# A change to a kernel

A Trainium2 kernel in raw Bass. Each change is traced through the code before it is run; then its result is given, and at the end why.

## The inputs

From the reference program:

~~~python
kernel_name = 'mk_metaformer_d4_conv_nchw256_r4_1cf09a'
~~~

The reference program's inputs, by name, type and shape:

~~~text
x: float32 [16, 64, 16, 16]
L0_conv_conv_up_w: float32 [32, 64, 3, 3]
L0_conv_conv_up_b: float32 [32]
L0_conv_centroids: float32 [32, 64]
L0_conv_upfc_w: float32 [64, 2048]
L0_conv_upfc_b: float32 [64]
L0_conv_t1_w: float32 [64, 128, 1, 1]
L0_conv_t1_b: float32 [64]
L0_conv_t2_w: float32 [64, 64, 1, 1]
L0_conv_t2_b: float32 [64]
L0_ffn_attention_mask: float32 [8, 1, 1, 1024]
L0_ffn_wr: float32 [64, 1]
L0_ffn_br: float32 [1]
L0_ffn_w1: float32 [64, 256]
L0_ffn_b1: float32 [256]
L0_ffn_w2: float32 [256, 64]
L0_ffn_b2: float32 [64]
L1_conv_w1: float32 [32, 64]
L1_conv_w2: float32 [64, 32]
L1_conv_w_enc: float32 [1, 64]
L1_conv_b_enc: float32 [1]
L1_ffn_gate_w: float32 [64, 16]
L1_ffn_gate_b: float32 [16]
L1_ffn_w1: float32 [16, 64, 128]
L1_ffn_w2: float32 [16, 64, 128]
L1_ffn_w3: float32 [16, 128, 64]
L2_conv_wq: float32 [128, 64]
L2_conv_wdw: float32 [64, 1, 3, 3]
L2_conv_wpw: float32 [256, 64]
L2_conv_wout: float32 [64, 128]
L2_conv_bout: float32 [64]
L2_ffn_Wr: float32 [64, 8]
L2_ffn_br: float32 [8]
L2_ffn_ln_g: float32 [8, 64]
L2_ffn_ln_b: float32 [8, 64]
L2_ffn_W1: float32 [8, 64, 256]
L2_ffn_b1: float32 [8, 256]
L2_ffn_W2: float32 [8, 256, 64]
L2_ffn_b2: float32 [8, 64]
L3_conv_w: float32 [64, 64, 3, 3]
L3_ffn_Wr: float32 [64, 8]
L3_ffn_br: float32 [8]
L3_ffn_W1: float32 [8, 64, 128]
L3_ffn_b1: float32 [8, 128]
L3_ffn_W2: float32 [8, 128, 64]
L3_ffn_b2: float32 [8, 64]
L3_ffn_gamma: float32 [64]
L3_ffn_beta: float32 [64]
~~~

## The kernel

This version passes the check below. Parts that the changes do not touch are left out, as marked.

~~~python
from contextlib import ExitStack, contextmanager
import concourse.bass as bass
from concourse import mybir
F32 = mybir.dt.float32
F32R = mybir.dt.float32r
I32 = mybir.dt.int32
ALU = mybir.AluOpType
ACT = mybir.ActivationFunctionType
X_AXIS = mybir.AxisListType.X
P = 128
B, C, H, W = 16, 64, 16, 16
PIX = H * W
TOK = B * PIX
NT = TOK // P
G = 4
TG = NT // G
BG = B // G
QG = BG // 2
CHUNK = 512
NCHUNK = TOK // CHUNK
PADW = W + 2
# ... lines 22 to 30 left out
def build(nc, a, out):
    ctx = ExitStack()
    with ctx:
# ... lines 34 to 64 left out
        def signals(*counts):
            made = {}
            for total, names in counts:
                for name in names.split():
                    handle, base = free.pop(0) if free else (sem(name), 0)
                    made[name] = Signal(handle, base)
                    made[name].total = total
            return made
        def retire(made):
            free.extend((x.sem, x.base + x.total) for name, x in made.items() if name[0] != "x")
        ps = ctx.enter_context(nc.psum_tensor("ps", [P, 8, 512], F32))
# ... lines 76 to 80 left out
        X = sb("X", [P, NT, C])
        XIN = sb("XIN", [P, B // 2, PIX])
        U = sb("U", [P, NT, C])
        Y = XIN[:, :, :].rearrange("p q s -> p (q s)").rearrange("p (t c) -> p t c", c=C)
        tok_tmp = [sb(f"tok_tmp{i}", [P, TG, C]) for i in range(2)]
        tok_split = [sb(f"tok_split{i}", [P, TG, 2, C], F32R) for i in range(2)]
# ... lines 87 to 94 left out
        rstd = sb("rstd", [P, NT])
# ... lines 96 to 101 left out
        padded_img = [sb(f"padded_img{i}", [P, BG, PADPIX], F32R) for i in range(2)]
# ... lines 103 to 167 left out
        w12_raw = sb("w12_raw", [P, 2, E1, H1], region="gated")
        w12 = sb("w12", [P, 2, 2, E1, H1], F32R, region="gated")
# ... lines 170 to 178 left out
        hid_buf += [tok_split[i][:, :, :, :].rearrange("p t h c -> p (t h c)").bitcast(F32)[:, j * CHUNK:(j + 1) * CHUNK]
# ... lines 180 to 235 left out
        conv_copy = [sb(f"conv_copy{i}", [P, CHUNK], region="last") for i in range(2)]
# ... lines 237 to 245 left out
        tsum = sb("tsum", [P, B], region="last")
        mean8 = sb("mean8", [P, B], region="last")
        im = [sb(f"im{i}", [B, E3], region="last") for i in range(8)]
        i1 = [sb(f"i1_{i}", [B, 1], region="last") for i in range(4)]
# ... lines 250 to 258 left out
        w1_pick = [sb(f"w1_pick{i}", [P, 2, H3], F32R, region="last") for i in range(8)]
        w2_pick = [sb(f"w2_pick{i}", [P, C], region="last") for i in range(8)]
        gelu_buf = [hid_buf[i // 2][:, (i % 2) * PIX:(i % 2 + 1) * PIX] for i in range(8)]
        sum_copy = [sb(f"sum_copy{i}", [P, PIX], region="last") for i in range(2)]
# ... lines 263 to 283 left out
        vlink, plink = vchain.link, pchain.link
# ... lines 285 to 288 left out
        s = {n: sem(n) for n in "x_in consts xt_ps xt_done".split()}
        w_loaded = {}
        def wdma(eng, key, dst, src):
# ... lines 292 to 294 left out
            with nc.allow_non_contiguous_dma(reason="small weights"):
                eng.dma_start(dst, src).then_inc(w_loaded[key][0], 16)
        def wwait(eng, key):
            eng.wait_ge(w_loaded[key][0], w_loaded[key][1])
# ... lines 299 to 323 left out
        def w0_tensor(pe):
            pe.wait_ge(s["consts"], NCONST)
            wwait(pe, "cu")
# ... lines 327 to 330 left out
            wwait(pe, "t1"); wwait(pe, "t2"); wwait(pe, "cent"); wwait(pe, "fc")
# ... lines 332 to 339 left out
        def w0_vector(dve):
            dve.memset(b_cu[K0:C, :], 0.0).then_inc(s["consts"], 1)
            dve.wait_ge(s_wt, 1)
            src = ps[0:C, 0, 0:9 * K0].rearrange("p (t k) -> p t k", k=K0)
            dve.tensor_copy(w_cu_t[0:C, :, :], src)
            vlink(dve.tensor_copy(w_cu_t[C:P, :, :], src))
# ... lines 346 to 371 left out
        def xt_scalar(act):
            for g in range(G):
                act.wait_ge(s["xt_ps"], g + 1)
                act.activation(X[:, g * TG:(g + 1) * TG, :].rearrange("p t c -> p (t c)"), ps[:, 4 + g, :],
                               ACT.Copy).then_inc(s["xt_done"], 1)
        def ln_stats(dve, g, src, ready):
            t0, t1_ = g * TG, (g + 1) * TG
            for t in range(TG):
                last = dve.bn_stats(ST[:, t0 + t, :], src[:, t, :])
# ... lines 381 to 388 left out
        def ln_stats_of(dve, g, x_sem, var_sem, per=1):
            dve.wait_ge(*x_sem(per * (g + 1)))
            ln_stats(dve, g, X[:, g * TG:(g + 1) * TG, :], var_sem)
            dve.wait_ge(*var_sem(g + 1))
        def ln_rstd(pool, g, eps, ready, done):
            t0, t1_ = g * TG, (g + 1) * TG
            pool.wait_ge(*ready(g + 1))
            pool.tensor_tensor(nmean[:, t0:t1_], mean2x[:, t0:t1_], neghalf[:, t0:t1_], ALU.mult)
# ... lines 397 to 405 stand in the diff
            last.then_inc(u_sem.sem, 1)
        STEPS = 6
        def chunk_stats(dve, i, src, ready, step):
            sl = bass.ts(i, 4)
            st = ST[:, sl, :]
            if step < 4:
                last = dve.bn_stats(ST[:, bass.ds(i * 4 + step, 1), :], src[:, bass.ds(i * 4 + step, 1), :])
                if step == 3:
                    vlink(last)
            elif step == 4:
# ... lines 416 to 421 left out
        def chunk_rstd(pool, eps, ready, done):
            with pchain.loop(0, NCHUNK, 2) as i:
# ... lines 424 to 427 left out
                plink(pool.tensor_tensor(rstd[:, sl], vpe[:, sl], neghalf[:, 0:4], ALU.pow))
                pool.tensor_tensor(nmr[:, sl], nmean[:, sl], rstd[:, sl], ALU.mult).then_inc(done.sem, 1)
        def chunk_norm(act, i, rstd_sem, u_sem, src=X, dst=U):
            act.wait_ge(*rstd_sem(i + 1))
            for t in range(4):
                one = bass.ds(i * 4 + t, 1)
                last = act.activation(dst[:, one, :], src[:, one, :], ACT.Identity, bias=nmr[:, one], scale=rstd[:, one])
            last.then_inc(u_sem.sem, 1)
        def chunk_splits(dve, u_sem, fs_sem, ps_sem, groups):
            for g in groups:
                dve.wait_ge(*u_sem(2 * g + 2))
# ... lines 439 to 451 stand in the diff
        def split(dve, us, u, ready):
            vlink(dve.tensor_copy(us[:, :, 0, :], u))
            dve.tensor_tensor(us[:, :, 1, :], u, us[:, :, 0, :].bitcast(F32), ALU.subtract).then_inc(ready.sem, 1)
        def transpose_tiles(pe, us, banks, done):
            for t in range(TG):
                last = pe.transpose(ps[:, banks[t // 4], (t % 4) * P:(t % 4 + 1) * P],
# ... lines 458 to 460 left out
        def to_padded(act, bank, xp, qi, done, extra_wait=None):
            v = ps[:, bank, :].rearrange("p (h r y x) -> p h r y x", h=2, r=2, x=W)
            for half in range(2):
                dst = xp[:, 2 * qi:2 * qi + 2, :].rearrange("p r (y x) -> p r y x", x=PADW)
                last = act.activation(dst[:, :, 1 + half * 8:9 + half * 8, 1:1 + W], v[:, half, :, :, :], ACT.Copy)
            last.then_inc(done.sem, 1)
        sig1 = signals((G, "c0_var c0_rstd c0_rstd2 c0_fs c0_xs c0_lt c0_sub c0_le c0_sa c0_up"),
                       (NCHUNK, "c0_ft_ps c0_ft c0_xt_ps c0_xp c0_cv_ps c0_cv"),
                       (1, "u_sq u_n2 u_sqrt u_tot u_tsq u_upn u_fc u_upv u_v u_vd"),
                       (NCHUNK, "t_h_ps t_h t_hs t_o_ps"), (G, "t_o x1"))
        m = dict(sig1)
        def c0_pool(pool):
            for g in range(G):
# ... lines 474 to 476 left out
                plink(pool.tensor_tensor(n2[:, sl], rstd[:, sl], rstd[:, sl], ALU.mult))
                plink(pool.tensor_tensor(n2b[:, sl], n2[:, sl], var[:, sl], ALU.mult))
                plink(pool.tensor_scalar(n2c[:, sl], n2b[:, sl], float(C), 1e-24, ALU.mult, ALU.max))
                pool.tensor_tensor(rn[:, sl], n2c[:, sl], neghalf[:, sl], ALU.pow).then_inc(m["c0_rstd2"].sem, 1)
        def c0_vector(dve):
            dve.wait_ge(s["consts"], NCONST)
            def stats(g):
                dve.wait_ge(s["xt_done"], g + 1)
                src = X[:, g * TG:(g + 1) * TG, :]
                ln_stats(dve, g, src, m["c0_var"])
            def norm(g):
                sl = slice(g * TG, (g + 1) * TG)
                src = X[:, sl, :]
                xc, us, xs, xn = tok_tmp[g % 2], tok_split[g % 2], unit_split[g % 2], unit_tok[g % 2]
                vlink(ln_center(dve, g, src, xc[:, :, :]))
                dve.wait_ge(*m["c0_rstd"](g + 1))
                vlink(dve.tensor_tensor(U[:, sl, :], xc[:, :, :], bc(rstd[:, sl], C), ALU.mult))
                if g >= 2:
                    dve.wait_ge(*m["c0_ft_ps"](2 * (g - 1)))
                split(dve, us, U[:, sl, :], m["c0_fs"])
# ... lines 497 to 500 left out
                vlink(dve.tensor_tensor(xn[:, :, 0:C], U[:, sl, :], bc(rn[:, sl], C), ALU.mult))
                split(dve, xs, xn[:, :, 0:C], m["c0_xs"])
# ... lines 503 to 523 left out
        def c0_scalar(act):
            act.wait_ge(s["consts"], NCONST)
            wwait(act, "b_cu")
            def move(g):
                for j in range(2):
                    act.wait_ge(*m["c0_ft_ps"](2 * g + j + 1))
                    act.activation(tokT[:, (2 * g + j) * 512:(2 * g + j + 1) * 512], ps[:, j, :], ACT.Copy).then_inc(m["c0_ft"].sem, 1)
# ... lines 531 to 552 left out
        def c0_tensor(pe):
            def first(g):
# ... lines 555 to 559 left out
                transpose_tiles(pe, tok_split[g % 2], (0, 1), m["c0_ft_ps"])
# ... lines 561 to 605 left out
        def u_vector(dve):
# ... lines 607 to 628 left out
            wwait(dve, "b_fc")
# ... lines 630 to 632 left out
            wwait(dve, "b_t1")
# ... lines 634 to 651 left out
        def t_tensor(pe):
            def hidden(j):
# ... lines 654 to 660 left out
                last.then_inc(m["t_h_ps"].sem, 1)
# ... lines 662 to 680 left out
        def t_scalar(act):
            act.wait_ge(*m["u_vd"](1))
            for j in range(NCHUNK):
                act.wait_ge(*m["t_h_ps"](j + 1))
                if j >= 2:
                    act.wait_ge(*m["t_hs"](j - 1))
                for r in range(2):
                    b = 2 * j + r
                    src = ps[:, 2 + j % 2, :].rearrange("p (h r s) -> p h r s", h=2, r=2)[:, :, r, :]
                    dst = mlp_hid[j % 2][:, :].rearrange("p (h r s) -> p h r s", h=2, r=2)[:, :, r, :]
                    last = act.activation(dst, src, ACT.Relu, bias=V[:, b:b + 1])
                last.then_inc(m["t_h"].sem, 1)
        def t_vector(dve):
            wwait(dve, "b_t2")
# ... lines 695 to 701 left out
            def fin(g):
# ... lines 703 to 709 left out
                dve.scalar_tensor_tensor(X[:, sl, :], mlp_out[g % 2][:, :, :], 0.0, X[:, sl, :], ALU.max,
# ... lines 711 to 719 left out
        sig2 = signals((G, "f_var f_rstd f_fs f_xu f_wl f_u f_yb x2"), (NCHUNK, "f_ft_ps f_ft f_y_ps f_y f_yt_ps"),
# ... lines 721 to 723 left out
            wdma(sp, "wr0", wr0[:, :], a["L0_ffn_wr"].rearrange("d o -> o d").to_broadcast([P, C]))
            wdma(sp, "wr0", br0[:, :], a["L0_ffn_br"].unsqueeze(0).to_broadcast([P, 1]))
            for h in range(2):
                wdma(sp, "f1", f1_raw[h * C:(h + 1) * C, :], a["L0_ffn_w1"])
            wdma(sp, "f2", b_f1[:, :], a["L0_ffn_b1"].rearrange("(h p) -> p h", p=P))
            wdma(sp, "f2", f2[:, :, :], a["L0_ffn_w2"].rearrange("(h p) o -> p h o", p=P))
            wdma(sp, "b_f2", b_f2[:, :], a["L0_ffn_b2"].unsqueeze(0).to_broadcast([P, C]))
# ... lines 731 to 744 stand in the diff
            for g in range(G):
                pe.wait_ge(*fs_sem(g + 1))
                if g >= 1:
                    pe.wait_ge(*ft_sem(2 * g))
                else:
                    for sem_, v in first_wait:
                        pe.wait_ge(*sem_(v))
                transpose_tiles(pe, tok_split[g % 2], (0, 1), ps_sem)
                if g >= 1 and then:
                    then(g - 1)
# ... lines 755 to 765 stand in the diff
                for j in (2 * g, 2 * g + 1):
                    act.wait_ge(*ps_sem(j + 1))
                    if sums is None:
                        act.activation(tokT[:, j * CHUNK:(j + 1) * CHUNK], ps[:, j % 2, :], ACT.Copy).then_inc(ft_sem.sem, 1)
                        continue
                    for r in range(2):
                        src, dst = [x.rearrange("p (h r s) -> p r h s", h=2, r=2)[:, r, :, :]
                                    for x in (ps[:, j % 2, :], tokT[:, j * CHUNK:(j + 1) * CHUNK])]
                        last = act.activation(dst, src, ACT.Copy, accum_out=sums[:, 2 * j + r:2 * j + r + 1])
                    last.then_inc(ft_sem.sem, 1)
        def f_pool(pool):
            ln_pool(pool, 1e-5, m["f_var"], m["f_rstd"])
            for g in range(G):
                sl = slice(g * TG, (g + 1) * TG)
# ... lines 780 to 785 stand in the diff
            def extra(g, sl):
                vlink(dve.tensor_tensor(tok_tmp[g % 2][:, :, :], U[:, sl, :], bcm(wr0[:, :], TG), ALU.mult))
                vlink(dve.tensor_reduce(R8[0][:, :], tok_tmp[g % 2][:, :, :], X_AXIS, ALU.add))
# ... lines 789 to 795 stand in the diff
            for i in range((TOPK0 + 1) // 8):
# ... lines 797 to 802 stand in the diff
            dve.wait_ge(*m["f_wm"](1))
            wwait(dve, "b_f2")
            for g in range(G):
                sl = slice(g * TG, (g + 1) * TG)
                dve.wait_ge(*m["f_yt_ps"](2 * g + 2))
                dve.wait_ge(*m["f_u"](g + 1))
                dve.tensor_tensor(Y[:, sl, :], ps[:, YB[g], :].rearrange("p (t c) -> p t c", c=C), bcm(b_f2[:, :], TG),
                                  ALU.add).then_inc(m["f_yb"].sem, 1)
                dve.wait_ge(*m["f_yb"](g + 1))
                vlink(dve.tensor_tensor(Y[:, sl, :], Y[:, sl, :], bc(wm[:, sl], C), ALU.mult))
                dve.tensor_tensor(X[:, sl, :], X[:, sl, :], Y[:, sl, :], ALU.add).then_inc(m["x2"].sem, 1)
                ln_stats_of(dve, g, m["x2"], m["v_var"])
        def f_weights(dve):
            wwait(dve, "f1")
            vlink(dve.tensor_copy(f1[:, 0, :], f1_raw[:, :]))
# ... lines 818 to 824 stand in the diff
                    act.wait_ge(*m["f_h_ps"](2 * j + hc + 1))
                    if j >= 2:
                        act.wait_ge(*m["f_y_ps"](j - 1))
                    act.activation(ffn_hid[j % 2][:, hc, :], ps[:, 2 + hc, :], ACT.Gelu_apprx_tanh,
                                   bias=b_f1[:, hc:hc + 1]).then_inc(m["f_h"].sem, 1)
            def move(j):
                act.wait_ge(*m["f_y_ps"](j + 1))
                if j >= 2:
                    act.wait_ge(*m["f_yt_ps"](j - 1))
                act.activation(ffn_outT[j % 2][:, :], ps[0:C, 4 + j % 2, :], ACT.Copy).then_inc(m["f_y"].sem, 1)
# ... lines 835 to 840 stand in the diff
            ln_tensor(pe, m["f_fs"], m["f_ft_ps"], m["f_ft"], [(m["u_vd"], 1)])
            pe.wait_ge(*m["f_wl"](G))
            for half in range(2):
                last = pe.transpose(ps[0:B, 7, half * P:(half + 1) * P], wl[:, half, :], ident[:, :])
            last.then_inc(m["f_tk_ps"].sem, 1)
            wwait(pe, "f2")
# ... lines 847 to 849 left out
            def hidden(j):
                pe.wait_ge(*m["f_ft"](j + 1))
# ... lines 852 to 865 left out
            def back(j):
                pe.wait_ge(*m["f_y"](j + 1))
                if j == 6:
                    pe.wait_ge(*m["f_yb"](1))
# ... lines 870 to 874 left out
            for j in range(NCHUNK + 1):
# ... lines 876 to 878 left out
                    outp(j)
                if j == 5:
                    pe.wait_ge(*m["f_mask"](1))
                    for half in range(2):
                        last = pe.transpose(ps[:, 7, half * B:(half + 1) * B], tk[:, half * P:(half + 1) * P], ident[0:B, 0:B])
                    last.then_inc(m["f_mt_ps"].sem, 1)
# ... lines 885 to 891 stand in the diff
            wdma(sp, "wenc", wenc[:, :], a["L1_conv_w_enc"].rearrange("o c -> c o"))
# ... lines 893 to 902 stand in the diff
            dve.tensor_scalar(pbit[0][:, :], pidx[:, :], 1, None, ALU.bitwise_and)
            vlink(dve.tensor_scalar(pbit[1][:, :], pidx[:, :], 4, None, ALU.logical_shift_right))
            vlink(dve.tensor_scalar(pbit[2][:, :], pbit[1][:, :], 1, None, ALU.bitwise_and))
            scale = 0.5 / (PIX // 4)
            dve.memset(band[:, 0:1], scale)
            dve.tensor_scalar(band[:, 1:2], pbit[0][:, :], 2 * scale, -scale, ALU.mult, ALU.add)
            vlink(dve.tensor_scalar(band[:, 2:3], pbit[2][:, :], 2 * scale, -scale, ALU.mult, ALU.add))
            dve.scalar_tensor_tensor(band[:, 3:4], band[:, 1:2], 1.0 / scale, band[:, 2:3], ALU.mult, ALU.mult).then_inc(m["v_band"].sem, 1)
            wwait(dve, "wenc")
            dve.wait_ge(s["consts"], NCONST)
            dve.tensor_scalar(wencb[:, :], ones[0:C, 0:C], wenc[:, :], None, ALU.mult).then_inc(m["v_band"].sem, 1)
        def v_vector(dve):
# ... lines 915 to 922 stand in the diff
            dve.wait_ge(*m["v_a"](1))
            A = ba[0][:, :, :]
            vlink(dve.tensor_reduce(bs[0][:, :], A, X_AXIS, ALU.max))
            vlink(dve.tensor_tensor(ba[1][:, :, :], A, bc(bs[0][:, :], 4), ALU.is_equal))
            vlink(dve.tensor_tensor(ba[2][:, :, :], ba[1][:, :, :], bcm(rev[0:C, 0:4], B), ALU.mult))
            vlink(dve.tensor_reduce(bs[1][:, :], ba[2][:, :, :], X_AXIS, ALU.max))
            vlink(dve.tensor_tensor(ba[1][:, :, :], ba[2][:, :, :], bc(bs[1][:, :], 4), ALU.is_equal))
            dve.wait_ge(*m["v_ori"](1))
            vlink(dve.tensor_tensor(ba[3][:, :, :], ba[1][:, :, :], o, ALU.mult))
            vlink(dve.tensor_reduce(bs[2][:, :], ba[3][:, :, :], X_AXIS, ALU.add))
            vlink(dve.tensor_tensor(ba[1][:, :, :], o, bc(bs[2][:, :], 4), ALU.subtract))
            vlink(dve.tensor_scalar(ba[2][:, :, :], ba[1][:, :, :], 0.0, None, ALU.max))
# ... lines 935 to 940 stand in the diff
                gate = ps[:, 4 + g, 0:BG * C].rearrange("p (q rc) -> p q rc", q=QG)
                gate = gate.unsqueeze(2).to_broadcast([P, QG, 2, P])
                u4 = U[:, sl, :].rearrange("p (q h r) c -> p q h (r c)", h=2, r=2)
                xc = tok_tmp[g % 2][:, :, :]
                vlink(dve.tensor_tensor(xc.rearrange("p (q h r) c -> p q h (r c)", h=2, r=2), u4, gate, ALU.mult))
                dve.tensor_tensor(X[:, sl, :], X[:, sl, :], xc, ALU.add).then_inc(m["x3"].sem, 1)
# ... lines 947 to 953 stand in the diff
                           bias=b_enc[:, :]).then_inc(m["v_a"].sem, 1)
            act.wait_ge(*m["v_s_ps"](1))
            act.activation(sg[:, :], ps[0:C, 3, 0:B], ACT.Sigmoid).then_inc(m["v_s"].sem, 1)
        def v_tensor(pe):
            wwait(pe, "l1w")
            pe.wait_ge(*m["f_wm"](1))
            pe.transpose(ps[0:C, 7, 64:96], l1w1_raw[:, :], ident[0:C // 2, 0:C // 2])
            pe.transpose(ps[0:C // 2, 7, 128:192], l1w2_raw[:, :], ident[0:C, 0:C]).then_inc(m["v_w_ps"].sem, 1)
            pe.wait_ge(*m["v_band"](2))
# ... lines 963 to 969 stand in the diff
            last.then_inc(m["v_ori_ps"].sem, 1)
            pe.wait_ge(*m["v_ori"](1))
            pe.matmul(ps[0:C, 1, 0:C], wencb[:, :], ori[:, :, :].rearrange("p b k -> p (b k)"), start=True,
                      stop=True).then_inc(m["v_lg_ps"].sem, 1)
            pe.wait_ge(*m["v_w"](1))
            pe.wait_ge(*m["v_y"](1))
# ... lines 976 to 981 left out
            for b in range(B):
                last = pe.matmul(ps[:, 4 + b // BG, (b % BG) * C:(b % BG + 1) * C], sg[:, b:b + 1].to_broadcast([C, P]),
                                 ident[0:C, 0:C], start=True, stop=True)
                if b % BG == BG - 1:
                    last.then_inc(m["v_sb_ps"].sem, 1)
# ... lines 987 to 1002 left out
        def router_logits(dve, mm, ne, bias, bank, rescale=None):
# ... lines 1004 to 1042 left out
        def router_move(act, mm):
            for j in range(NCHUNK):
                act.wait_ge(*mm["dt_ps"](j + 1))
                act.activation(dispT[:, j * CHUNK:(j + 1) * CHUNK], ps[:, 4 + j % 4, :], ACT.Copy).then_inc(mm["dt"].sem, 1)
        N1 = NCHUNK * E1
        retire(sig2)
        e1 = signals((G, "var rstd fs xu ds"), (G, "lg_ps"), (1, "sub exp"), (NCHUNK, "ft_ps ft dt_ps dt x"), (N1, "act h_ps h2_ps d_ps"),
                     (2 + N1, "m1 hid"), (8 + N1, "o_ps"), (1 + NCHUNK, "oc t_ps ta"))
        prep = signals((1, "filled emptied bias_ps bias att"), (E2, "hi lo"))
        s_w12 = sem("w12_split")
        s_w12h = sem("w12_hi")
        s_gw = sem("gw_split")
        s_sel = sem("sel_ready")
        def e1_sync(sp):
# ... lines 1057 to 1059 left out
            for h in range(2):
                for k, nm in enumerate(("L1_ffn_w1", "L1_ffn_w2")):
                    wdma(sp, "w12", w12_raw[h * C:(h + 1) * C, k, :, :], a[nm].rearrange("e d h -> d e h"))
            wdma(sp, "w3", w3[:, :, :], a["L1_ffn_w3"].rearrange("e h o -> h e o"))
        def e1_weights_vector(dve):
            dve.wait_ge(s["consts"], NCONST)
            dve.memset(disp_split[0][:, :, :].bitcast(F32), 0.0)
            dve.memset(disp_split[1][:, :, :].bitcast(F32), 0.0)
            vlink(dve.tensor_tensor(self32[:, :], ident[:, 0:E1], ident[:, 32:32 + E1], ALU.add))
            dve.tensor_copy(sel[:, :], self32[:, :]).then_inc(s_sel, 1)
# ... lines 1070 to 1087 stand in the diff
                pool.tensor_tensor(w1_6[:, 1, e, :], w1_whole[:, 1, e, :], w1_6[:, 0, e, :].bitcast(F32),
                                   ALU.subtract).then_inc(prep["lo"].sem, 1)
        def experts_finish(dve, mm, i):
            dve.wait_ge(*mm["t_ps"](i + 2))
            dve.tensor_reduce(out_sum[:, :, :], ps[:, 7, :].rearrange("p (t h c) -> p t c h", h=2, c=C), X_AXIS,
                              ALU.add).then_inc(mm["ta"].sem, 1)
            dve.wait_ge(*mm["ta"](i + 2))
            xs = X[:, bass.ts(i, 4), :]
# ... lines 1096 to 1100 left out
        def prep_tensor(pe, e):
            if e == 1:
                wwait(pe, "datt")
                wwait(pe, "e2s")
# ... lines 1105 to 1112 left out
            if e == 10:
                pe.wait_ge(*prep["emptied"](1))
                wwait(pe, "e2w1")
# ... lines 1116 to 1160 left out
        def prep_scalar(act, e):
            if e >= 8:
                f = e - 8
                if f == 0:
                    act.wait_ge(*prep["emptied"](1))
                    wwait(act, "e2w1")
                act.activation(w1_whole[:, 1, f, :], w1_raw[:, f, :], ACT.Copy, scale=lng[:, f:f + 1])
# ... lines 1168 to 1174 stand in the diff
            dve.sem_inc(mm["hid"].sem, 2)
            dve.sem_inc(mm["ta"].sem, 1)
            def gate(i, e):
                dve.wait_ge(*mm["act"](i * E1 + (e + 1)))
                dve.wait_ge(*mm["h2_ps"](i * E1 + (e + 1)))
                dve.wait_ge(*mm["o_ps"](i * E1 + (e + 1)))
                dve.tensor_tensor(hid_buf[e % 8][:, :], act_buf[e % 2][:, :], ps[:, 2 + e % 2, :], ALU.mult).then_inc(mm["m1"].sem, 1)
# ... lines 1182 to 1185 left out
            def chunk(i, prev):
                for e in range(E1):
# ... lines 1188 to 1196 left out
                    if 6 < e <= 6 + STEPS and prev is not None:
                        chunk_stats(dve, prev, X, m["d_var"], e - 7)
            chunk(0, None)
            with vchain.loop(1, NCHUNK, 3) as i:
                chunk(i, i - 1)
            weigh(NCHUNK - 1, E1 - 1)
            dve.wait_ge(*mm["o_ps"](N1 + 8))
            chunk_splits(dve, m["d_u"], m["d_fs"], m["d_ft_ps"], (0, 1))
            experts_finish(dve, mm, NCHUNK - 1)
            for step in range(STEPS):
# ... lines 1207 to 1213 stand in the diff
            def chunk(i, prev):
                for e in range(E1):
                    act.wait_ge(*mm["h_ps"](i * E1 + (e + 1)))
                    act.wait_ge(*mm["m1"](i * E1 + (e + 1)))
                    act.activation(act_buf[e % 2][:, :], ps[:, e % 2, :], ACT.Silu).then_inc(mm["act"].sem, 1)
                    if prev is None:
                        prep_scalar(act, e)
# ... lines 1221 to 1224 left out
            def move(i):
                act.wait_ge(*mm["o_ps"](i * E1 + (E1 + 8)))
                act.wait_ge(*mm["t_ps"](i + 1))
                act.activation(out_copy[:, :], ps[:, 6, :], ACT.Copy).then_inc(mm["oc"].sem, 1)
# ... lines 1229 to 1233 left out
        def e1_tensor(pe):
            mm = e1
            pe.wait_ge(s_gw, 1)
            pe.wait_ge(*m["x3"](G))
            ln_tensor(pe, mm["fs"], mm["ft_ps"], mm["ft"], then=lambda g: router_tensor(pe, g, gw2, E1, 6, mm["lg_ps"]))
            def hidden(i, e):
                pe.wait_ge(*mm["m1"](i * E1 + (e + 1)))
                for k in range(2):
                    for part in range(2):
                        last = pe.matmul(ps[:, 2 * k + e % 2, :], w12[:, part, k, e, :], tokT[:, bass.ts(i, CHUNK)],
# ... lines 1244 to 1250 left out
            wwait(pe, "w3")
            pe.wait_ge(*mm["dt"](NCHUNK))
            pe.sem_inc(mm["o_ps"].sem, 8)
            pe.sem_inc(mm["t_ps"].sem, 1)
# ... lines 1255 to 1295 left out
        retire(sig3)
        sig5 = signals((G, "d_fs d_qe d_qn d_y x5"), (3, "d_hm"), (1, "d_cw"),
# ... lines 1298 to 1318 left out
        def quantise(dve, step):
            if step == 0:
                wwait(dve, "cw")
# ... lines 1322 to 1324 left out
            if step == 1:
# ... lines 1326 to 1330 left out
            if step == 2:
# ... lines 1332 to 1335 left out
            if step == 3:
# ... lines 1337 to 1339 left out
            if step == 4:
# ... lines 1341 to 1343 left out
            if step == 5:
# ... lines 1345 to 1347 left out
            if step == 6:
                vlink(dve.tensor_scalar(cw_q1, cw_q[:, :], 7.0, -7.0, ALU.min, ALU.max))
                vlink(dve.tensor_scalar(cw_q[:, :], cw_q1, amax[3][:, :], None, ALU.mult))
            if step == 7:
                vlink(dve.tensor_tensor(cw_q1, cw_q[:, :], cw_raw, ALU.subtract))
                dve.tensor_tensor(cw_q[:, :], cw_raw, cw_q1, ALU.add).then_inc(m["d_cw"].sem, 1)
        def second_stats(dve, g):
            ln_norm_vector(dve, g, e2["rstd"], e2["xu"])
            ln_stats(dve, g, U[:, g * TG:(g + 1) * TG, :], e2["var2"])
            dve.wait_ge(*e2["var2"](g + 1))
        def d_vector(dve):
# ... lines 1359 to 1402 left out
            for g in range(G):
# ... lines 1404 to 1408 left out
                dve.tensor_tensor(X[:, sl, :], X[:, sl, :], tok_tmp[g % 2][:, :, :], ALU.add).then_inc(m["x5"].sem, 1)
# ... lines 1410 to 1413 left out
        def d_scalar(act):
            def padded(g):
                if g >= 2:
                    act.wait_ge(*m["d_cv_ps"](2 * (g - 1)))
                for j in range(2):
                    act.wait_ge(*m["d_ft_ps"](2 * g + j + 1))
                    act.activation(tokT[:, (2 * g + j) * CHUNK:(2 * g + j + 1) * CHUNK], ps[:, j, :], ACT.Copy)
# ... lines 1421 to 1427 left out
            def q_move(g):
                for j in range(2):
                    act.wait_ge(*m["d_qt_ps"](2 * g + j + 1))
                    act.activation(q_T[:, (2 * g + j) * CHUNK:(2 * g + j + 1) * CHUNK], ps[:, j, :], ACT.Copy).then_inc(m["d_qt"].sem, 1)
            def kd(j):
# ... lines 1433 to 1435 left out
                act.activation(kv_in[j % 2][:, :], ps[:, 4, :], ACT.Copy).then_inc(m["d_kd"].sem, 1)
            def kexp(j):
# ... lines 1438 to 1440 left out
                act.activation(v_tok[j % 2][:, :, :].rearrange("p t c -> p (t c)"), ps[:, 6, :], ACT.Copy).then_inc(m["d_v"].sem, 1)
# ... lines 1442 to 1447 left out
            def kt(j):
                act.wait_ge(*m["d_kt_ps"](j + 1))
                act.activation(k_tok[j % 2][:, :, :].rearrange("p t c -> p (t c)"), ps[:, 7, :], ACT.Copy).then_inc(m["d_kt"].sem, 1)
# ... lines 1451 to 1464 left out
            wwait(act, "datt")
            for j in range(NCHUNK):
# ... lines 1467 to 1470 left out
                if j % 2 == 1 and j >= 3:
                    ln_norm(act, j // 2 - 1, e2["rstd"], e2["xu"])
            ln_norm(act, G - 1, e2["rstd"], e2["xu"])
        def d_tensor(pe):
            pe.wait_ge(*e1["ta"](NCHUNK + 1))
            pe.wait_ge(*prep["att"](1))
            def tr(g):
# ... lines 1478 to 1480 left out
                transpose_tiles(pe, tok_split[g % 2], (0, 1), m["d_ft_ps"])
# ... lines 1482 to 1579 left out
        e2 = signals((G, "var rstd xu var2 rstd2 xu2 fs ds"), (G, "lg_ps"), (1, "sub exp"), (NCHUNK, "ft_ps ft dt_ps dt x"),
                     (4 + NCHUNK * U2, "act"), (NCHUNK * U2, "h_ps"), (NCHUNK * E2, "d_ps"), (3 + NCHUNK * U2, "hid"),
                     (8 + NCHUNK * U2, "o_ps"), (1 + NCHUNK, "oc t_ps ta"))
        def e2_sync(sp):
# ... lines 1584 to 1589 left out
            sp.wait_ge(*m["x3"](1))
# ... lines 1591 to 1596 left out
        def e2_pool(pool):
            ln_rstd(pool, 0, 1e-5, e2["var"], e2["rstd"])
            for g in range(G):
                if g + 1 < G:
                    ln_rstd(pool, g + 1, 1e-5, e2["var"], e2["rstd"])
# ... lines 1602 to 1630 left out
        def e2_vector(dve):
# ... lines 1632 to 1635 left out
            for g in range(G):
                ln_norm_vector(dve, g, mm["rstd2"], mm["xu2"], src=U, dst=tok_tmp[g % 2])
                if g >= 2:
                    dve.wait_ge(*mm["ft_ps"](2 * (g - 1)))
                split(dve, tok_split[g % 2], tok_tmp[g % 2][:, :, :], mm["fs"])
            def rescale(dve, r1):
                r2 = route[2][:, :, 0:E2]
                dve.tensor_tensor(r8[6][:, :], vpe[:, :], rstd[:, :], ALU.mult)
# ... lines 1644 to 1649 left out
            dve.sem_inc(mm["hid"].sem, 3)
            dve.sem_inc(mm["ta"].sem, 1)
# ... lines 1652 to 1656 left out
            def chunk(i, prev):
                for u in range(U2):
# ... lines 1659 to 1663 left out
                    if 6 < u <= 6 + STEPS and prev is not None:
                        chunk_stats(dve, prev, X, m["q_var"], u - 7)
# ... lines 1666 to 1671 left out
            for step in range(STEPS):
                chunk_stats(dve, NCHUNK - 1, X, m["q_var"], step)
        def e2_scalar(act):
            mm = e2
            for g in range(G + 1):
                if g < G:
                    if g >= 2:
                        act.wait_ge(*mm["fs"](g - 1))
                    ln_norm(act, g, mm["rstd2"], mm["xu2"], src=U, dst=tok_tmp[g % 2])
                if g >= 1:
                    for j in (2 * g - 2, 2 * g - 1):
                        act.wait_ge(*mm["ft_ps"](j + 1))
                        act.activation(tokT[:, j * CHUNK:(j + 1) * CHUNK], ps[:, j % 2, :], ACT.Copy).then_inc(mm["ft"].sem, 1)
            act.wait_ge(*prep["bias"](1))
            act.sem_inc(mm["act"].sem, 4)
            router_scalar(act, mm, E2)
            router_move(act, mm)
            act.sem_inc(mm["oc"].sem, 1)
            def chunk(i, prev):
                for u in range(U2):
# ... lines 1692 to 1694 left out
                    if u == 12 and prev is None:
                        wwait(act, "i8")
                        act.activation(w1_8[:, :, 0, :], w1_8raw[:, :, :], ACT.Copy).then_inc(m["q_i8hi"].sem, 1)
# ... lines 1698 to 1701 left out
            def move(i):
                act.wait_ge(*mm["o_ps"](i * U2 + (U2 + 8)))
                act.wait_ge(*mm["t_ps"](i + 1))
                act.activation(out_copy[:, :], ps[:, 6, :], ACT.Copy).then_inc(mm["oc"].sem, 1)
# ... lines 1706 to 1710 left out
        def e2_tensor(pe):
            mm = e2
            ln_tensor(pe, mm["fs"], mm["ft_ps"], mm["ft"], then=lambda g: router_tensor(pe, g, gw2_6, E2, 7, mm["lg_ps"]))
# ... lines 1714 to 1724 left out
            wwait(pe, "e2w2")
            pe.wait_ge(*mm["dt"](NCHUNK))
            pe.sem_inc(mm["o_ps"].sem, 8)
            pe.sem_inc(mm["t_ps"].sem, 1)
# ... lines 1729 to 1768 left out
        sig7 = signals((G, "q_fs"), (NCHUNK, "q_var q_rstd q_u q_ft_ps q_xp q_cv_ps q_cv q_t_ps q_ta x7"),
# ... lines 1770 to 1777 left out
        def q_vector(dve):
            chunk_splits(dve, m["q_u"], m["q_fs"], m["q_ft_ps"], (2, 3))
            for j in range(NCHUNK):
# ... lines 1781 to 1785 left out
                dve.tensor_tensor(X[:, sl, :], X[:, sl, :], out_sum[:, :, :], ALU.add).then_inc(m["x7"].sem, 1)
# ... lines 1787 to 1789 left out
        def q_scalar(act):
# ... lines 1791 to 1796 left out
            def move(j):
# ... lines 1798 to 1800 left out
                act.activation(conv_copy[j % 2][:, :], ps[:, 2 + j % 2, :], ACT.Copy).then_inc(m["q_cv"].sem, 1)
# ... lines 1802 to 1807 left out
        def q_tensor(pe):
            pe.wait_ge(*m["q_w"](1))
            def tr(g):
# ... lines 1811 to 1813 left out
                transpose_tiles(pe, tok_split[g % 2], (0, 1), m["q_ft_ps"])
# ... lines 1815 to 1846 left out
        sig8 = signals((G, "i_var i_rstd i_fs i_u z_var z_rstd z_u x8"), (NCHUNK, "i_ft_ps i_ft"),
# ... lines 1848 to 1860 left out
            wdma(sp, "i8", w2_8[:, :, :], a["L3_ffn_W2"].rearrange("e f o -> f e o"))
            wdma(sp, "i8", b1_8[:, :], a["L3_ffn_b1"])
            wdma(sp, "i8", b2_8[:, :], a["L3_ffn_b2"])
        def i_pool(pool):
            ln_pool(pool, 1e-5, m["i_var"], m["i_rstd"])
            ln_pool(pool, 1e-5, m["z_var"], m["z_rstd"])
# ... lines 1867 to 1873 stand in the diff
            vlink(dve.tensor_tensor(im[0][:, :], ps[0:B, 3, 0:E3], br_8[:, :], ALU.add))
            vlink(dve.tensor_reduce(i1[0][:, :], im[0][:, :], X_AXIS, ALU.max))
            dve.tensor_scalar(im[1][:, :], im[0][:, :], i1[0][:, :], None, ALU.subtract).then_inc(m["i_l"].sem, 1)
            dve.wait_ge(*m["i_e"](1))
            vlink(dve.tensor_reduce(i1[0][:, :], im[2][:, :], X_AXIS, ALU.add))
            vlink(dve.reciprocal(i1[1][:, :], i1[0][:, :]))
# ... lines 1880 to 1922 left out
            dve.sem_inc(m["i_z"].sem, 2)
            dve.wait_ge(*m["q_i8lo"](1))
            def finish(two, p):
                i = two * 2 + p
                dve.wait_ge(*m["i_t_ps"](two * 2 + (p + 3)))
                us_ = U[:, bass.ts(i, 4), :]
# ... lines 1929 to 1946 left out
            def zstats(g):
                ln_stats(dve, g, U[:, g * TG:(g + 1) * TG, :], m["z_var"])
                dve.wait_ge(*m["z_var"](g + 1))
            zstats(0)
            for g in range(G):
                sl = slice(g * TG, (g + 1) * TG)
                xc = tok_tmp[g % 2][:, :, :]
                if g + 1 < G:
                    zstats(g + 1)
                ln_norm_vector(dve, g, m["z_rstd"], m["z_u"], src=U, dst=tok_tmp[g % 2])
                vlink(dve.tensor_tensor(xc, xc, bcm(gam[:, :], TG), ALU.mult))
# ... lines 1958 to 1964 stand in the diff
            act.activation(im[2][:, :], im[1][:, :], ACT.Exp).then_inc(m["i_e2"].sem, 1)
            act.wait_ge(*m["i_w"](1))
            act.activation(i1[1][:, :], i1[0][:, :], ACT.Exp).then_inc(m["i_we"].sem, 1)
            act.wait_ge(*m["i_ready"](1))
            act.sem_inc(m["i_yc"].sem, 2)
            act.sem_inc(m["i_h"].sem, 4)
# ... lines 1971 to 1989 left out
            for g in range(G):
                if g >= 2:
                    act.wait_ge(*m["x8"](g - 1))
                ln_norm(act, g, m["z_rstd"], m["z_u"], src=U, dst=tok_tmp[g % 2])
        def i_tensor(pe):
            pe.wait_ge(*m["x7"](NCHUNK))
            ln_tensor(pe, m["i_fs"], m["i_ft_ps"], m["i_ft"])
            pe.wait_ge(*m["i_mean"](1))
            wwait(pe, "i8")
# ... lines 1999 to 2014 left out
            pe.wait_ge(*m["i_ft"](NCHUNK))
            pe.sem_inc(m["i_y_ps"].sem, 8)
            pe.sem_inc(m["i_t_ps"].sem, 2)
# ... lines 2018 to 2054 left out
        def o_tensor(pe):
            for g in range(G):
# ... lines 2057 to 2059 left out
                for i in range(4):
                    t = g * TG + 2 * i
                    last = pe.transpose(ps[:, g % 2, i * P:(i + 1) * P], X[:, t:t + 2, :].rearrange("p t c -> p (t c)"), ident[:, :])
                last.then_inc(s_ot, 1)
        OUTB = XIN
        def o_scalar(act):
            for g in range(G):
                act.wait_ge(s_ot, g + 1)
                act.activation(OUTB[:, 2 * g:2 * g + 2, :].rearrange("p q s -> p (q s)"), ps[:, g % 2, :], ACT.Copy).then_inc(s_oc, 1)
# ... lines 2069 to 2081 left out
            d_sync(sp)
            e2_sync(sp)
            q_sync(sp)
            i_sync(sp)
            o_sync(sp)
        @block.gpsimd
        def _(pool):
# ... lines 2089 to 2094 stand in the diff
            e2_pool(pool)
            q_pool(pool)
            i_pool(pool)
        @block.scalar
        def _(act):
            xt_scalar(act)
            c0_scalar(act)
            u_scalar(act)
# ... lines 2103 to 2109 stand in the diff
            q_scalar(act)
            i_scalar(act)
            o_scalar(act)
        @block.vector
        def _(dve):
            vlink(dve.memset(b2_6[:, :], 0.0))
            w0_vector(dve)
            c0_vector(dve)
            u_vector(dve)
# ... lines 2119 to 2127 stand in the diff
            q_vector(dve)
            i_vector(dve)
        @block.tensor
        def _(pe):
            w0_tensor(pe)
            xt_tensor(pe)
            c0_tensor(pe)
# ... lines 2135 to 2158 left out
~~~

## The check

Each version is built for the chip and then run in the instruction-level simulator with its race detector on. The run must end, and the outputs must be finite and agree with the reference within bounds. A version can fail by a data race, a semaphore race, a deadlock, NaN or inf, wrong values, a read of memory that it has not written, or a refusal by the build. The simulator fills memory that was never written with NaN and refuses most reads of bytes that still belong to an earlier tile.

## Change 1, to the kernel above

~~~diff
--- before.py
+++ after.py
@@ -397,9 +397,9 @@
             plink(pool.tensor_scalar(vpe[:, t0:t1_], var[:, t0:t1_], eps, None, ALU.add))
             plink(pool.tensor_tensor(rstd[:, t0:t1_], vpe[:, t0:t1_], neghalf[:, t0:t1_], ALU.pow))
             pool.tensor_tensor(nmr[:, t0:t1_], nmean[:, t0:t1_], rstd[:, t0:t1_], ALU.mult).then_inc(done.sem, 1)
-        def ln_norm(act, g, rstd_sem, u_sem, src=X, dst=None):
+        def ln_norm(act, g, rstd_sem, u_sem, src=X, dst=None, by_dve=TG // 2):
             act.wait_ge(*rstd_sem(g + 1))
-            for t in range(TG // 2, TG):
+            for t in range(by_dve, TG):
                 tt = g * TG + t
                 last = act.activation(U[:, tt, :] if dst is None else dst[:, t, :], src[:, tt, :], ACT.Identity,
                                       bias=nmr[:, tt:tt + 1], scale=rstd[:, tt:tt + 1])
@@ -439,13 +439,15 @@
                 if g >= 2:
                     dve.wait_ge(*ps_sem(2 * (g - 1)))
                 split(dve, tok_split[g % 2], U[:, g * TG:(g + 1) * TG, :], fs_sem)
-        def ln_norm_vector(dve, g, rstd_sem, u_sem, src=X, dst=None):
-            dve.wait_ge(*rstd_sem(g + 1))
-            for t in range(TG // 2):
+        def ln_norm_vector(dve, g, rstd_sem, u_sem, src=X, dst=None, by_dve=TG // 2):
+            if by_dve:
+                dve.wait_ge(*rstd_sem(g + 1))
+            for t in range(by_dve):
                 tt = g * TG + t
                 last = dve.tensor_scalar(U[:, tt, :] if dst is None else dst[:, t, :], src[:, tt, :], rstd[:, tt:tt + 1],
                                          nmr[:, tt:tt + 1], ALU.mult, ALU.add)
-            vlink(last)
+            if by_dve:
+                vlink(last)
             dve.wait_ge(*u_sem(g + 1))
         def ln_center(dve, g, src, dst):
             return dve.scalar_tensor_tensor(dst, bc(mean2x[:, g * TG:(g + 1) * TG], C), -0.5, src, ALU.mult, ALU.add)
@@ -731,14 +733,13 @@
         def ln_pool(pool, eps, var_sem, rstd_sem):
             for g in range(G):
                 ln_rstd(pool, g, eps, var_sem, rstd_sem)
-        def ln_vector(dve, rstd_sem, u_sem, fs_sem, ps_sem, do_split=True, extra=None):
+        def ln_vector(dve, rstd_sem, u_sem, fs_sem, ps_sem, extra=None, by_dve=TG // 2):
             for g in range(G):
                 sl = slice(g * TG, (g + 1) * TG)
-                ln_norm_vector(dve, g, rstd_sem, u_sem)
-                if do_split:
-                    if g >= 2:
-                        dve.wait_ge(*ps_sem(2 * (g - 1)))
-                    split(dve, tok_split[g % 2], U[:, sl, :], fs_sem)
+                ln_norm_vector(dve, g, rstd_sem, u_sem, by_dve=by_dve)
+                if g >= 2:
+                    dve.wait_ge(*ps_sem(2 * (g - 1)))
+                split(dve, tok_split[g % 2], U[:, sl, :], fs_sem)
                 if extra:
                     extra(g, sl)
         def ln_tensor(pe, fs_sem, ps_sem, ft_sem, first_wait=(), then=None):
@@ -755,11 +756,11 @@
             if then:
                 pe.wait_ge(*ft_sem(2 * G))
                 then(G - 1)
-        def ln_scalar(act, rstd_sem, u_sem, ps_sem, ft_sem, first_wait=(), sums=None):
-            ln_norm(act, 0, rstd_sem, u_sem)
+        def ln_scalar(act, rstd_sem, u_sem, ps_sem, ft_sem, first_wait=(), sums=None, by_dve=TG // 2):
+            ln_norm(act, 0, rstd_sem, u_sem, by_dve=by_dve)
             for g in range(G):
                 if g + 1 < G:
-                    ln_norm(act, g + 1, rstd_sem, u_sem)
+                    ln_norm(act, g + 1, rstd_sem, u_sem, by_dve=by_dve)
                 if g == 0:
                     for sem_, v in first_wait:
                         act.wait_ge(*sem_(v))
@@ -780,6 +781,7 @@
                 pool.wait_ge(*m["f_fs"](g + 1))
                 pool.tensor_tensor(X[:, sl, :], X[:, sl, :], U[:, sl, :], ALU.add).then_inc(m["f_u"].sem, 1)
         wl_q = wl[:, :, :].rearrange("p h (q r) -> p q h r", r=2)
+        F_DVE = 2
         YB = (6, 0, 1, 6)
         def f_vector(dve):
             wwait(dve, "wr0")
@@ -789,7 +791,7 @@
                 dve.tensor_scalar(wl_q[:, QG * g:QG * (g + 1), :, :], R8[0][:, :].rearrange("p (q h r) -> p q h r", h=2, r=2),
                                   br0[:, :], None, ALU.add).then_inc(m["f_wl"].sem, 1)
                 dve.wait_ge(*m["f_wl"](g + 1))
-            ln_vector(dve, m["f_rstd"], m["f_xu"], m["f_fs"], m["f_ft_ps"], extra=extra)
+            ln_vector(dve, m["f_rstd"], m["f_xu"], m["f_fs"], m["f_ft_ps"], extra=extra, by_dve=F_DVE)
             dve.memset(tk[:, PIX:PIX + 1], 3.0e38)
             dve.wait_ge(*m["f_tk_ps"](1))
             vlink(dve.tensor_copy(tk[:, 0:PIX], ps[0:B, 7, 0:PIX]))
@@ -797,6 +799,7 @@
                 vlink(dve.max(m8[:, :], tk[:, :]))
                 vlink(dve.match_replace(tk[:, :], m8[:, :], tk[:, :], -3.0e38))
             dve.tensor_scalar(tk[:, 0:PIX], tk[:, 0:PIX], -2.9e38, None, ALU.is_le).then_inc(m["f_mask"].sem, 1)
+            v_consts(dve)
             dve.wait_ge(*m["f_mt_ps"](1))
             dve.tensor_tensor(wm[:, :].rearrange("p (q h r) -> p q h r", h=2, r=2),
                               ps[:, 7, 0:2 * B].rearrange("p (h q r) -> p q h r", h=2, r=2), wl_q, ALU.mult).then_inc(m["f_wm"].sem, 1)
@@ -818,7 +821,7 @@
             dve.tensor_tensor(f1[:, 1, :], f1_raw[:, :], f1[:, 0, :].bitcast(F32), ALU.subtract).then_inc(s_f1, 1)
         s_f1 = sem("f1_split")
         def f_scalar(act):
-            ln_scalar(act, m["f_rstd"], m["f_xu"], m["f_ft_ps"], m["f_ft"], [(m["t_h_ps"], NCHUNK)])
+            ln_scalar(act, m["f_rstd"], m["f_xu"], m["f_ft_ps"], m["f_ft"], [(m["t_h_ps"], NCHUNK)], by_dve=F_DVE)
             wwait(act, "f2")
             def gelu(j):
                 for hc in range(2):
@@ -835,6 +838,7 @@
             for j in range(NCHUNK + 1):
                 if j < NCHUNK:
                     gelu(j)
+                    e1_weights_scalar(act, j)
                 if j >= 1:
                     move(j - 1)
         def f_tensor(pe):
@@ -885,7 +889,7 @@
                 if j >= 1:
                     back(j - 1)
         retire(sig1)
-        sig3 = signals((G, "v_var v_rstd v_u v_norm v_sb_ps x3"), (2, "v_bits v_band"),
+        sig3 = signals((G, "v_var v_rstd v_u v_sb_ps x3"), (2, "v_bits v_band"),
                        (1, "v_ori_ps v_ori v_lg_ps v_a v_y v_h_ps v_h v_s_ps v_s v_w_ps v_w"))
         m.update(sig3)
         def v_sync(sp):
@@ -893,10 +897,11 @@
             wdma(sp, "wenc", b_enc[:, :], a["L1_conv_b_enc"].unsqueeze(0).to_broadcast([C, 1]))
             wdma(sp, "l1w", l1w1_raw[:, :], a["L1_conv_w1"])
             wdma(sp, "l1w", l1w2_raw[:, :], a["L1_conv_w2"])
-        def v_pool(pool):
+        def v_iota(pool):
             pool.iota(pidx[:, :], pattern=[[0, 1]], base=0, channel_multiplier=1).then_inc(m["v_bits"].sem, 1)
             pool.iota(rev[:, :], pattern=[[-1, 16]], base=16, channel_multiplier=0,
                       allow_small_or_imprecise_dtypes=True).then_inc(m["v_bits"].sem, 1)
+        def v_pool(pool):
             ln_pool(pool, 1e-6, m["v_var"], m["v_rstd"])
         def v_consts(dve):
             dve.wait_ge(*m["v_bits"](2))
@@ -915,8 +920,6 @@
             dve.wait_ge(*m["v_w_ps"](1))
             dve.tensor_copy(l1w1T[:, :], ps[0:C, 7, 64:96])
             dve.tensor_copy(l1w2T[:, :], ps[0:C // 2, 7, 128:192]).then_inc(m["v_w"].sem, 1)
-            ln_vector(dve, m["v_rstd"], m["v_u"], None, None, do_split=False,
-                      extra=lambda g, sl: dve.sem_inc(m["v_norm"].sem, 1))
             o = ori[:, :, :]
             dve.wait_ge(*m["v_ori_ps"](1))
             dve.tensor_copy(o.rearrange("p b k -> p (b k)"), ps[0:C, 0, 0:C]).then_inc(m["v_ori"].sem, 1)
@@ -935,6 +938,7 @@
             dve.tensor_reduce(bs[3][:, :], ba[2][:, :, :], X_AXIS, ALU.add).then_inc(m["v_y"].sem, 1)
             dve.wait_ge(*m["v_h_ps"](1))
             dve.tensor_scalar(hq[:, :], ps[0:C // 2, 2, 0:B], 0.0, None, ALU.max).then_inc(m["v_h"].sem, 1)
+            e1_weights_vector(dve)
             for g in range(G):
                 sl = slice(g * TG, (g + 1) * TG)
                 dve.wait_ge(*m["v_sb_ps"](g + 1))
@@ -947,7 +951,7 @@
                 ln_stats_of(dve, g, m["x3"], e1["var"])
         def v_scalar(act):
             for g in range(G):
-                ln_norm(act, g, m["v_rstd"], m["v_u"])
+                ln_norm(act, g, m["v_rstd"], m["v_u"], by_dve=0)
             act.wait_ge(*m["v_lg_ps"](1))
             wwait(act, "wenc")
             act.activation(ba[0][:, :, :].rearrange("p b k -> p (b k)"), ps[0:C, 1, 0:C], ACT.Sigmoid,
@@ -963,7 +967,7 @@
             for b in range(B):
                 q, r = b // 2, b % 2
                 if b % BG == 0:
-                    pe.wait_ge(*m["v_norm"](b // BG + 1))
+                    pe.wait_ge(*m["v_u"](b // BG + 1))
                 for half in range(2):
                     last = pe.matmul(ps[0:C, 0, 4 * b:4 * b + 4], U[:, 4 * q + 2 * half + r, :], band[:, :],
                                      start=(half == 0), stop=(half == 1))
@@ -1070,18 +1074,19 @@
             wwait(dve, "gw")
             vlink(dve.tensor_copy(gw2[:, 0, :], gw[:, :]))
             dve.tensor_tensor(gw2[:, 1, :], gw[:, :], gw2[:, 0, :].bitcast(F32), ALU.subtract).then_inc(s_gw, 1)
-        def e1_weights_scalar(act):
-            wwait(act, "w12")
-            for k in range(2):
-                for i in range(4):
-                    act.activation(w12[:, 0, k, 4 * i:4 * i + 4, :], w12_raw[:, k, 4 * i:4 * i + 4, :], ACT.Copy).then_inc(s_w12h, 1)
-        def e1_pool(pool):
+        def e1_weights_scalar(act, step):
+            k, i = step // 4, step % 4
+            if step == 0:
+                wwait(act, "w12")
+            act.activation(w12[:, 0, k, 4 * i:4 * i + 4, :], w12_raw[:, k, 4 * i:4 * i + 4, :], ACT.Copy).then_inc(s_w12h, 1)
+        def e1_weights_pool(pool):
             for k in range(2):
                 for i in range(4):
                     sl = slice(4 * i, 4 * i + 4)
                     pool.wait_ge(s_w12h, 4 * k + i + 1)
                     pool.tensor_tensor(w12[:, 1, k, sl, :], w12_raw[:, k, sl, :], w12[:, 0, k, sl, :].bitcast(F32),
                                        ALU.subtract).then_inc(s_w12, 1)
+        def e1_pool(pool):
             ln_pool(pool, 1e-5, e1["var"], e1["rstd"])
             for e in range(E2):
                 pool.wait_ge(*prep["hi"](e + 1))
@@ -1168,7 +1173,7 @@
                 act.activation(w1_6[:, 0, f, :], w1_raw[:, f, :], ACT.Copy, scale=lng[:, f:f + 1]).then_inc(prep["hi"].sem, 1)
         def e1_vector(dve):
             mm = e1
-            ln_vector(dve, mm["rstd"], mm["xu"], mm["fs"], mm["ft_ps"])
+            ln_vector(dve, mm["rstd"], mm["xu"], mm["fs"], mm["ft_ps"], by_dve=0)
             dve.sem_inc(mm["m1"].sem, 2)
             router_logits(dve, mm, E1, b_gw[:, :], 6)
             router_top2(dve, mm, E1)
@@ -1207,7 +1212,7 @@
                 chunk_stats(dve, NCHUNK - 1, X, m["d_var"], step)
         def e1_scalar(act):
             mm = e1
-            ln_scalar(act, mm["rstd"], mm["xu"], mm["ft_ps"], mm["ft"])
+            ln_scalar(act, mm["rstd"], mm["xu"], mm["ft_ps"], mm["ft"], by_dve=0)
             router_scalar(act, mm, E1)
             router_move(act, mm)
             act.sem_inc(mm["oc"].sem, 1)
@@ -1867,7 +1872,7 @@
         HB, SUM, BACK = (2, 3, 4, 5), (6, 1), (7, 0)
         def i_vector(dve):
             wwait(dve, "i8")
-            ln_vector(dve, m["i_rstd"], m["i_u"], m["i_fs"], m["i_ft_ps"])
+            ln_vector(dve, m["i_rstd"], m["i_u"], m["i_fs"], m["i_ft_ps"], by_dve=4)
             dve.wait_ge(*m["i_ft"](NCHUNK))
             dve.tensor_scalar(mean8[:, :], tsum[:, :], 1.0 / PIX, None, ALU.mult).then_inc(m["i_mean"].sem, 1)
             dve.wait_ge(*m["i_lg_ps"](1))
@@ -1958,7 +1963,7 @@
                 vlink(dve.tensor_tensor(xc, xc, bcm(bet[:, :], TG), ALU.add))
                 dve.tensor_tensor(X[:, sl, :], X[:, sl, :], xc, ALU.add).then_inc(m["x8"].sem, 1)
         def i_scalar(act):
-            ln_scalar(act, m["i_rstd"], m["i_u"], m["i_ft_ps"], m["i_ft"], sums=tsum)
+            ln_scalar(act, m["i_rstd"], m["i_u"], m["i_ft_ps"], m["i_ft"], sums=tsum, by_dve=4)
             act.wait_ge(*m["i_l"](1))
             act.activation(im[2][:, :], im[1][:, :], ACT.Exp).then_inc(m["i_e"].sem, 1)
             act.wait_ge(*m["i_l2"](1))
@@ -2089,6 +2094,8 @@
             consts_pool(pool)
             c0_pool(pool)
             f_pool(pool)
+            v_iota(pool)
+            e1_weights_pool(pool)
             v_pool(pool)
             e1_pool(pool)
             d_pool(pool)
@@ -2103,7 +2110,6 @@
             t_scalar(act)
             f_scalar(act)
             v_scalar(act)
-            e1_weights_scalar(act)
             e1_scalar(act)
             d_scalar(act)
             e2_scalar(act)
@@ -2119,9 +2125,7 @@
             t_vector(dve)
             f_weights(dve)
             f_vector(dve)
-            v_consts(dve)
             v_vector(dve)
-            e1_weights_vector(dve)
             e1_vector(dve)
             d_vector(dve)
             e2_vector(dve)
~~~

### Trace

1. Hunks in order.
- `ln_norm`, `ln_norm_vector`: new `by_dve`; at 0, DVE skips the rstd wait and the vlink. Touches U, rstd, nmr, u_sem.
- `ln_vector`, `ln_scalar`: `do_split` goes, `by_dve` is passed on.
- f phase: `F_DVE = 2`; `v_consts` moves between `f_mask` and the `f_mt_ps` wait.
- `f_scalar`: one `e1_weights_scalar(act, j)` per j; w12, w12_raw, s_w12h.
- sig3 loses `v_norm`; the pool iotas become `v_iota`.
- v phase: `ln_vector` goes, ACT does by_dve=0, PE waits `v_u`; `e1_weights_vector` moves ahead of the x3 loop.
- `e1_pool` is split; `e1_weights_pool` runs before `v_pool`.
- e1 uses by_dve=0, i uses by_dve=4; the engine blocks are reordered.

2. Tile coverage. TOK = 16*256 = 4096, NT = 32, G = 4, TG = 8. For f, DVE has t = 0..1 and ACT `range(2, 8)`, 6 tiles. For v and e1, ACT has `range(0, 8)` and DVE none. For i, 4 equals TG//2, so nothing alters. The ACT and DVE sides receive equal values in f (F_DVE both), e1 (0 both) and i (4 both). Every tile has exactly one writer, and `last` is bound on ACT in each case. With by_dve=0 the unbound `last` on DVE is guarded by `if by_dve`.

3. Is U complete before DVE splits it in e1? `dve.wait_ge(*u_sem(g + 1))` remains outside the guard. ACT increments once per g on its last tile; the Trainium skill says ACT is strict FIFO and an attached update fires on completion. The g=0 split needs xu 1, g=3 needs xu 4. In f, DVE's own two tiles are still closed by `vlink(last)`.

4. Removed in v: DVE's v_rstd wait, its v_u wait and `v_norm`. PE now waits `v_u(b // BG + 1)`: b=0 needs 1, b=4 needs 2, b=12 needs 4. ACT produces all 8 tiles of each group, so PE reads finished U. DVE later reads U in `u4`: it has passed `v_ori_ps(1)`, which PE raises after v_u(4). That also orders ACT's reads of X, rstd and nmr before DVE's x3 writes and before the e1 var that lets Pool rewrite rstd. The removed waits are covered.

5. Could ACT overwrite U too early? In v, group g needs v_rstd(g+1), from Pool after v_var(g+1), from DVE after `f_u(g + 1)`: Pool's read of U is complete. DVE's own `extra` read was earlier on its queue, with linked results. In e1, ACT needs e1 rstd(g+1), hence DVE's var after x3 of g, hence DVE's U read; PE's band reads precede v_ori_ps. Both write-after-read pairs are ordered.

6. `v_consts` earlier. Who raises v_bits to 2? Pool's `v_iota`, placed right after `f_pool`, where the iotas already stood. `f_pool` needs f_var and f_fs(1..4), and `ln_vector` has issued all four f_fs before v_consts. DVE therefore does not wait on itself. `wdma(sp, "wenc", ...)` is the first statement of `v_sync`, with no wait on v work in front of it there. pidx is written by iota before `pbit[0]` reads it; ones is closed by `consts`. The operands are unchanged from the earlier place. PE's j == 5 wait needs f_mask, raised before v_consts. DVE then waits f_mt_ps, which PE can reach. The allocations of band, pbit and wencb are left out.

7. Are the reused semaphores of sig3 still live at this earlier time? If the free list was empty at sig1, sig3 pops v_var on c0_var, v_rstd on c0_rstd, v_u on c0_rstd2, v_sb_ps on c0_fs, x3 on c0_xs, v_bits on c0_lt, v_band on c0_sub. By v_bits, Pool has seen f_fs(4), which needed ACT's f_xu and PE's f_ft_ps; all four engines have left c0. So no c0 wait or increment is pending. Removing one name shifts the rest: sig1 has 10+6+10+4+1 = 31 names less x1, so 30 retired; sig3 takes 17 and 13 remain for e1, from var to x. The next e1 names (act onward) fall on f semaphores, used in e1, when f has ended. The shift holds.

8. w12 in f_scalar. Step j gives k = j//4, i = j%4: j=0 (0,0), j=3 (0,3), j=4 (1,0), j=7 (1,3). Eight increments of s_w12h, in the order Pool expects with `4 * k + i + 1` = 1..8. The j guard excludes j = 8. `wwait(act, "w12")` at j=0 orders the raw bytes, and in-place ACT order covers the rest. Pool reads hi after its own s_w12h value.

9. Does that new wait close a cycle? ACT at j=0 blocks after gelu(0) until the w12 DMA. SP issues it in `e1_sync`, whose first lines (1057-1059) are left out, as is the sharing of region "gated". A gate there on f_wm or x2 would be circular, since those need ACT's later gelu and moves; a gate on conv or t work would not. The printed lines show no such gate, so nothing established follows.

10. Pool's delay. `e1_weights_pool` waits for ACT through j=7. gelu(7) needs f_y_ps(6); PE's back(6) needs f_yb(1); DVE needs f_wm, f_yt_ps and f_u, the last already issued by f_pool. None needs v_rstd, so Pool is released, then serves v_pool. PE's `s_w12`, waiting on Pool, can only come earlier than before.

11. `e1_weights_vector` before x3. It waits `gw` and consts, memsets disp_split, writes self32, sel and gw2. DVE has passed `v_h_ps`, so PE is beyond f. The x3 loop uses tok_tmp, U, X, the buffers of `ln_stats_of` and banks 4..7, none of those names. The gw load is an SP line left out; e2's printed `x3(1)` wait sits in a later `e2_sync`. self32 is linked before sel copies it; gw2 part 0 is linked before the subtract.

12. Names at call time: m gains sig3 and the e1 helpers exist before the blocks run. No printed caller still passes `do_split`.

13. Weighing: the riskiest new access is ACT's early write of w12, with its wait in f_scalar; `wwait(act, "w12")` orders the data, while the gate on SP's load is unseen and is the main residual risk of a hang. PE's read of U is closed by `v_u`. No printed line yields a fault, so the forecast is a pass.

Verdict before the run: it passes the check (chance of passing: 77 in 100).

### Result

The version failed with a data race.

~~~text
PsumBankConflict: PSUM bank conflict (core 0): PE WRITE(ps) and the earlier DVE READ(ps) both use PSUM bank 0, partitions 0-31, and nothing orders them: the earlier instruction is DVE instruction #307 and engine PE is only synchronized with DVE instructions through #306.
Prior Instruction I-2719 : DVE TensorTensor wait:S[f_u]>=2 out=[dt.float32@XIN_55_set+512:[[2048, 128], [1, 512]]] in=[dt.float32@ps_set:[[4096, 128], [1, 512]], dt.float32@b_f2_134_set:[[64, 128], [0, 8], [1, 64]]] op=AluOpType.add  update:S[f_yb]++1
Current Instruction I-5686 :  PE Matmult wait:S[c0_rstd2]>=5 out=[dt.float32@ps_set:[[4096, 64], [1, 4]]] in=[dt.float32@band_53_set:[[4, 128], [1, 4]], dt.float32@U_56_set:[[2048, 128], [1, 64]]] start_tensor_calc=True stop_tensor_calc=False tile_size=(128, 64) tile_position=(0, 0) 
~~~

## Trying a fix

The message sets PE's first ori matmul (out 64 partitions by 4 columns of bank 0, wait `c0_rstd2` >= 5, which is `v_u(1)`) against DVE #307. That is the Y add with `f_u` >= 2, so g = 1, and `YB[1]` is 0. PE's known point, #306, ends group 0: `v_u(1)` needs `v_rstd(1)`, hence only `v_var(1)`. `f_wm` and, since `v_consts` moved before the Y loop, `v_band(2)` also precede #307. Formerly `v_norm(1)` followed that loop on DVE; replacing it by `v_u` set the fault off. PE must learn that group 1's read is finished before writing bank 0: `f_yb(2)`. Restoring `v_norm`, or moving `v_consts` back, would undo the change. Banks 1 and later are written after `v_ori(1)`, which follows all Y reads; bank 7 follows `f_wm`.

~~~diff
--- before.py
+++ after.py
@@ -965,4 +965,5 @@
             pe.transpose(ps[0:C // 2, 7, 128:192], l1w2_raw[:, :], ident[0:C, 0:C]).then_inc(m["v_w_ps"].sem, 1)
             pe.wait_ge(*m["v_band"](2))
+            pe.wait_ge(*m["f_yb"](2))
             for b in range(B):
                 q, r = b // 2, b % 2
~~~

The increment of `f_yb(2)` sits on the reading add itself, so bank 0 is free when PE passes. DVE needs only `f_yt_ps(4)` and `f_u(2)`, both raised without PE's v work, so no cycle appears. The later `f_yb` increments follow the two counted ones on DVE's queue, and no count changes. The run had already passed the early w12 wait; what remains is a hidden race on left-out buffer sharing, such as `disp_split` in the moved weights code. Chance of passing: 85 in 100.

The patched version passed the check.

The run confirms that waiting for group 1's bank 0 read clears the fault and that the version passes; it was not run on a chip. The patch cures the fault and gives up only PE's freedom to start the ori matmuls before that read. Three wordings go too far. "Replacing it by `v_u` set the fault off" names half of the cause: `v_band(2)`, raised after the Y loop, would still have ordered the read if `v_consts` had stayed there. "DVE needs only `f_yt_ps(4)` and `f_u(2)`" omits earlier waits such as `f_mt_ps(1)` and `v_bits(2)`. Moving `v_consts` back "would undo the change" holds for one part of it.

## Why change 1 failed

The rule that decides is that two engines must be ordered on a shared PSUM bank and quadrant; it comes from the Trainium skill's PSUM page. Before the change two increments protected the read, `v_norm(1)` and `v_band(2)`, both raised after the Y loop. Either alone was enough, so the fault needs both edits: the replacement of `v_norm` by `v_u`, and the move of `v_consts` ahead of the Y loop. A chip would be exposed: the page says overlap raises PSUM_COLLISION and spoils reads, and an early write would replace unread results. Whether the two overlap in time on a chip was not tried.

The trace in hindsight. The forecast was wrong at step 4, which ended "The removed waits are covered". It tested `v_u` only for U and, through `v_ori_ps`, for X, rstd and nmr, and assumed without checking that an ACT signal carried the DVE ordering that `v_norm` had carried for PSUM. No step named bank 0, although `ps[0:C, 0, 4 * b:4 * b + 4]` and `YB = (6, 0, 1, 6)` are both printed.

Step 5 had the telling chain, v_u from v_rstd from v_var per group, and did not note that for g=0 it ends before DVE's second trip. Step 6 checked what the moved `v_consts` needs, not what its `v_band` increment had guaranteed to PE. Step 10 quoted `f_yb(1)` without asking which bank f_yb(2) guards.

Step 7 also miscounts. sig1 has 32 names, since `t_o x1` is two, so 31 are retired. sig3 takes 18, not 17. The remainder of 13 is right.

Step 13 is false where it says that no printed line yields a fault: the bank 0 read, the bank 0 write and the signals between them are all printed.

To carry over. When a wait is moved to another engine's signal, or its increment is moved earlier, list every buffer and PSUM bank that the waiting engine touches next. For each, check that the new signal or some other wait that remains comes after the last conflicting access by another engine, group by group. For a shared PSUM bank and quadrant, count reads as well as writes.
